# Attention and feed-forward phase reworked around row- and column-tiled matmuls, with PSUM and SBUF tiles regrouped

A Trainium2 kernel in Tile, reviewed for correctness before it was run.

## The reference

~~~python
import numpy as np
import jax
import jax.numpy as jnp
def _softmax(x, axis=-1):
    return jax.nn.softmax(x, axis=axis)
def _gelu(x):
    return jax.nn.gelu(x, approximate=True)
def _silu(x):
    return jax.nn.silu(x)
def _sigmoid(x):
    return jax.nn.sigmoid(x)
def _layernorm(x, axis=-1, eps=1e-5):
    m = jnp.mean(x, axis=axis, keepdims=True)
    v = jnp.var(x, axis=axis, keepdims=True)
    return (x - m) / jnp.sqrt(v + eps)
def _scatter_add(tgt, idx, src, axis=0):
    return tgt.at[idx].add(src)
def _segment_sum(src, seg, n):
    return jax.ops.segment_sum(src, seg, n)
kernel_name = 'mk_conv_attn_hybrid_d2_conv_nchw384_bd3b13'
def setup_inputs(seed: int = 0):
    np.random.seed(seed)
    _w = jnp.asarray
    def _rec_inputs():
        import jax
        import jax.numpy as jnp
        _gk = jax.random.key(seed)
        x = -0.0005963 + 1.001 * jax.random.normal(jax.random.fold_in(_gk, 1), (8, 384, 32, 32), jnp.float32)
        return x
    x = _rec_inputs()
    def _L0_conv_setup():
        import jax, jax.numpy as jnp
        import numpy as np
        D_STATE = 16
        D_CONV = 4
        def rmsnorm(x, w, eps=1e-06):
            return x * jax.lax.rsqrt(jnp.mean(x * x, axis=-1, keepdims=True) + eps) * w
        def silu(x):
            return x * jax.nn.sigmoid(x)
        def mamba(x, in_proj_w, conv1d_w, conv1d_b, x_proj_w, dt_proj_w, dt_proj_b, A_log, D_param, out_proj_w):
            B, L, C = x.shape
            dt_rank = dt_proj_w.shape[1]
            xz = jnp.einsum('blc,ec->ble', x, in_proj_w)
            u, z = jnp.split(xz, 2, axis=-1)
            uc = jax.lax.conv_general_dilated(u.transpose(0, 2, 1), conv1d_w[:, None, :], (1,), [(D_CONV - 1, 0)], dimension_numbers=('NCH', 'OIH', 'NCH'), feature_group_count=C)
            u = silu((uc + conv1d_b[None, :, None]).transpose(0, 2, 1))
            x_dbl = jnp.einsum('blc,ec->ble', u, x_proj_w)
            dt, Bm, Cm = jnp.split(x_dbl, [dt_rank, dt_rank + D_STATE], axis=-1)
            delta = jax.nn.softplus(jnp.einsum('blr,dr->bld', dt, dt_proj_w) + dt_proj_b)
            A = -jnp.exp(A_log)
            deltaA = jnp.exp(delta[..., None] * A)
            deltaBu = (delta * u)[..., None] * Bm[:, :, None, :]
            def step(h, inp):
                dA, dBu, c = inp
                h = dA * h + dBu
                return (h, jnp.einsum('bdn,bn->bd', h, c))
            h0 = jnp.zeros((B, C, D_STATE), x.dtype)
            _, ys = jax.lax.scan(step, h0, (deltaA.transpose(1, 0, 2, 3), deltaBu.transpose(1, 0, 2, 3), Cm.transpose(1, 0, 2)))
            y = ys.transpose(1, 0, 2) + u * D_param
            y = y * silu(z)
            return jnp.einsum('bld,od->blo', y, out_proj_w)
        key = jax.random.key(seed)
        ks = jax.random.split(key, 10)
        B, C, H, W = (8, 384, 32, 32)
        dt_rank = 24
        s = 0.02
        f32 = jnp.float32
        return {'x': jax.random.normal(ks[0], (B, C, H, W), f32), 'norm_w': jnp.ones((C,), f32), 'in_proj_w': jax.random.normal(ks[1], (2 * C, C), f32) * s, 'conv1d_w': jax.random.normal(ks[2], (C, D_CONV), f32) * 0.2, 'conv1d_b': jnp.zeros((C,), f32), 'x_proj_w': jax.random.normal(ks[3], (dt_rank + 2 * D_STATE, C), f32) * s, 'dt_proj_w': jax.random.normal(ks[4], (C, dt_rank), f32) * 0.1, 'dt_proj_b': jax.random.uniform(ks[5], (C,), f32, -4.0, -2.0), 'A_log': jnp.log(jnp.tile(jnp.arange(1, D_STATE + 1, dtype=f32), (C, 1))), 'D_param': jnp.ones((C,), f32), 'out_proj_w': jax.random.normal(ks[6], (C, C), f32) * s, 'scale_mod': jnp.full((1,), 0.25, f32), 'dw_w': jax.random.normal(ks[7], (C, 3, 3), f32) * 0.1, 'dw_b': jnp.zeros((C,), f32), 'res_scale': jnp.full((1,), 0.5, f32)}
    _L0_conv_all = _L0_conv_setup()
    _L0_conv_in = {k: v for k, v in _L0_conv_all.items() if k in ('norm_w', 'in_proj_w', 'conv1d_w', 'conv1d_b', 'x_proj_w', 'dt_proj_w', 'dt_proj_b', 'A_log', 'D_param', 'out_proj_w', 'scale_mod', 'dw_w', 'dw_b', 'res_scale', )}
    del _L0_conv_all
    def _L1_attn_setup():
        import jax, jax.numpy as jnp
        import numpy as np
        B, T, C = (4, 2048, 384)
        NUM_HEADS, HEAD_SIZE = (6, 64)
        key = jax.random.key(seed)
        ks = jax.random.split(key, 6)
        s = 1.0 / np.sqrt(C)
        return {'x': jax.random.normal(ks[0], (B, T, C), dtype=jnp.float32), 'Wq': jax.random.normal(ks[1], (C, NUM_HEADS * HEAD_SIZE), dtype=jnp.float32) * s, 'bq': jnp.zeros((NUM_HEADS * HEAD_SIZE,), dtype=jnp.float32), 'Wk': jax.random.normal(ks[2], (C, NUM_HEADS * HEAD_SIZE), dtype=jnp.float32) * s, 'bk': jnp.zeros((NUM_HEADS * HEAD_SIZE,), dtype=jnp.float32), 'Wv': jax.random.normal(ks[3], (C, NUM_HEADS * HEAD_SIZE), dtype=jnp.float32) * s, 'bv': jnp.zeros((NUM_HEADS * HEAD_SIZE,), dtype=jnp.float32), 'Wo': jax.random.normal(ks[4], (NUM_HEADS * HEAD_SIZE, C), dtype=jnp.float32) * s, 'bo': jnp.zeros((C,), dtype=jnp.float32)}
    _L1_attn_all = _L1_attn_setup()
    _L1_attn_in = {k: v for k, v in _L1_attn_all.items() if k in ('Wq', 'bq', 'Wk', 'bk', 'Wv', 'bv', 'Wo', 'bo', )}
    del _L1_attn_all
    def _L1_ffn_setup():
        import jax, jax.numpy as jnp
        import numpy as np
        D_MODEL = 384
        D_FF = 1536
        key = jax.random.key(seed)
        k_x, k1, k2, k3, k4 = jax.random.split(key, 5)
        std = 0.02
        return {'x': jax.random.normal(k_x, (16, 2048, D_MODEL), dtype=jnp.float32), 'c_fc_1': std * jax.random.normal(k1, (1536, 32), dtype=jnp.float32), 'c_fc_2': std * jax.random.normal(k2, (1, 12), dtype=jnp.float32), 'c_proj_1': std * jax.random.normal(k3, (32, 1536), dtype=jnp.float32), 'c_proj_2': std * jax.random.normal(k4, (12, 1), dtype=jnp.float32)}
    _L1_ffn_all = _L1_ffn_setup()
    _L1_ffn_in = {k: v for k, v in _L1_ffn_all.items() if k in ('c_fc_1', 'c_fc_2', 'c_proj_1', 'c_proj_2', )}
    del _L1_ffn_all
    return {
        "x": x,
        "L0_conv_norm_w": _L0_conv_in["norm_w"],
        "L0_conv_in_proj_w": _L0_conv_in["in_proj_w"],
        "L0_conv_conv1d_w": _L0_conv_in["conv1d_w"],
        "L0_conv_conv1d_b": _L0_conv_in["conv1d_b"],
        "L0_conv_x_proj_w": _L0_conv_in["x_proj_w"],
        "L0_conv_dt_proj_w": _L0_conv_in["dt_proj_w"],
        "L0_conv_dt_proj_b": _L0_conv_in["dt_proj_b"],
        "L0_conv_A_log": _L0_conv_in["A_log"],
        "L0_conv_D_param": _L0_conv_in["D_param"],
        "L0_conv_out_proj_w": _L0_conv_in["out_proj_w"],
        "L0_conv_scale_mod": _L0_conv_in["scale_mod"],
        "L0_conv_dw_w": _L0_conv_in["dw_w"],
        "L0_conv_dw_b": _L0_conv_in["dw_b"],
        "L0_conv_res_scale": _L0_conv_in["res_scale"],
        "L1_attn_Wq": _L1_attn_in["Wq"],
        "L1_attn_bq": _L1_attn_in["bq"],
        "L1_attn_Wk": _L1_attn_in["Wk"],
        "L1_attn_bk": _L1_attn_in["bk"],
        "L1_attn_Wv": _L1_attn_in["Wv"],
        "L1_attn_bv": _L1_attn_in["bv"],
        "L1_attn_Wo": _L1_attn_in["Wo"],
        "L1_attn_bo": _L1_attn_in["bo"],
        "L1_ffn_c_fc_1": _L1_ffn_in["c_fc_1"],
        "L1_ffn_c_fc_2": _L1_ffn_in["c_fc_2"],
        "L1_ffn_c_proj_1": _L1_ffn_in["c_proj_1"],
        "L1_ffn_c_proj_2": _L1_ffn_in["c_proj_2"],
    }
def reference(x, L0_conv_norm_w, L0_conv_in_proj_w, L0_conv_conv1d_w, L0_conv_conv1d_b, L0_conv_x_proj_w, L0_conv_dt_proj_w, L0_conv_dt_proj_b, L0_conv_A_log, L0_conv_D_param, L0_conv_out_proj_w, L0_conv_scale_mod, L0_conv_dw_w, L0_conv_dw_b, L0_conv_res_scale, L1_attn_Wq, L1_attn_bq, L1_attn_Wk, L1_attn_bk, L1_attn_Wv, L1_attn_bv, L1_attn_Wo, L1_attn_bo, L1_ffn_c_fc_1, L1_ffn_c_fc_2, L1_ffn_c_proj_1, L1_ffn_c_proj_2):
    import jax
    import jax.numpy as jnp
    def _L0_conv_ref(x, norm_w, in_proj_w, conv1d_w, conv1d_b, x_proj_w, dt_proj_w, dt_proj_b, A_log, D_param, out_proj_w, scale_mod, dw_w, dw_b, res_scale):
        import jax, jax.numpy as jnp
        import numpy as np
        D_STATE = 16
        D_CONV = 4
        def rmsnorm(x, w, eps=1e-06):
            return x * jax.lax.rsqrt(jnp.mean(x * x, axis=-1, keepdims=True) + eps) * w
        def silu(x):
            return x * jax.nn.sigmoid(x)
        def mamba(x, in_proj_w, conv1d_w, conv1d_b, x_proj_w, dt_proj_w, dt_proj_b, A_log, D_param, out_proj_w):
            B, L, C = x.shape
            dt_rank = dt_proj_w.shape[1]
            xz = jnp.einsum('blc,ec->ble', x, in_proj_w)
            u, z = jnp.split(xz, 2, axis=-1)
            uc = jax.lax.conv_general_dilated(u.transpose(0, 2, 1), conv1d_w[:, None, :], (1,), [(D_CONV - 1, 0)], dimension_numbers=('NCH', 'OIH', 'NCH'), feature_group_count=C)
            u = silu((uc + conv1d_b[None, :, None]).transpose(0, 2, 1))
            x_dbl = jnp.einsum('blc,ec->ble', u, x_proj_w)
            dt, Bm, Cm = jnp.split(x_dbl, [dt_rank, dt_rank + D_STATE], axis=-1)
            delta = jax.nn.softplus(jnp.einsum('blr,dr->bld', dt, dt_proj_w) + dt_proj_b)
            A = -jnp.exp(A_log)
            deltaA = jnp.exp(delta[..., None] * A)
            deltaBu = (delta * u)[..., None] * Bm[:, :, None, :]
            def step(h, inp):
                dA, dBu, c = inp
                h = dA * h + dBu
                return (h, jnp.einsum('bdn,bn->bd', h, c))
            h0 = jnp.zeros((B, C, D_STATE), x.dtype)
            _, ys = jax.lax.scan(step, h0, (deltaA.transpose(1, 0, 2, 3), deltaBu.transpose(1, 0, 2, 3), Cm.transpose(1, 0, 2)))
            y = ys.transpose(1, 0, 2) + u * D_param
            y = y * silu(z)
            return jnp.einsum('bld,od->blo', y, out_proj_w)
        B, C, H, W = x.shape
        x_cl = x.transpose(0, 2, 3, 1)
        xn_cl = rmsnorm(x_cl, norm_w)
        x_norm = xn_cl.transpose(0, 3, 1, 2)
        x_flat = xn_cl.reshape(B, H * W, C)
        mparams = (in_proj_w, conv1d_w, conv1d_b, x_proj_w, dt_proj_w, dt_proj_b, A_log, D_param, out_proj_w)
        fwd = mamba(x_flat, *mparams)
        bwd = jnp.flip(mamba(jnp.flip(x_flat, axis=1), *mparams), axis=1)
        g = (fwd + bwd) * scale_mod
        global_feat = g.reshape(B, H, W, C).transpose(0, 3, 1, 2)
        conv = jax.lax.conv_general_dilated(x_norm, dw_w[:, None, :, :], (1, 1), [(1, 1), (1, 1)], dimension_numbers=('NCHW', 'OIHW', 'NCHW'), feature_group_count=C)
        local_feat = jax.nn.sigmoid(conv + dw_b[None, :, None, None]) * x_norm
        return x + res_scale * (global_feat + local_feat)
    def _L1_attn_ref(x, Wq, bq, Wk, bk, Wv, bv, Wo, bo):
        import jax, jax.numpy as jnp
        import numpy as np
        B, T, C = (4, 2048, 384)
        NUM_HEADS, HEAD_SIZE = (6, 64)
        b, t, c = x.shape
        h, d = (NUM_HEADS, HEAD_SIZE)
        q = (x @ Wq + bq).reshape(b, t, h, d)
        k = (x @ Wk + bk).reshape(b, t, h, d)
        v = (x @ Wv + bv).reshape(b, t, h, d)
        scores = jnp.einsum('bthd,bshd->bhts', q, k) / jnp.sqrt(jnp.float32(d))
        causal = jnp.tril(jnp.ones((t, t), dtype=bool))
        scores = jnp.where(causal, scores, -jnp.inf)
        weights = jax.nn.softmax(scores, axis=-1)
        ctx = jnp.einsum('bhts,bshd->bthd', weights, v).reshape(b, t, h * d)
        return ctx @ Wo + bo
    def _L1_ffn_ref(x, c_fc_1, c_fc_2, c_proj_1, c_proj_2):
        import jax, jax.numpy as jnp
        import numpy as np
        D_MODEL = 384
        D_FF = 1536
        w_fc = jnp.kron(c_fc_1, c_fc_2)
        w_proj = jnp.kron(c_proj_1, c_proj_2)
        h = x @ w_fc.T
        h = jax.nn.gelu(h, approximate=False)
        out = h @ w_proj.T
        return out
    def _gn(v, G=32, eps=1e-5):
        B_, C_, H_, W_ = v.shape
        g = v.reshape(B_, G, C_ // G, H_, W_)
        m = jnp.mean(g, axis=(2, 3, 4), keepdims=True)
        s = jnp.var(g, axis=(2, 3, 4), keepdims=True)
        return ((g - m) / jnp.sqrt(s + eps)).reshape(v.shape)
    def _ln_c(v, eps=1e-6):
        m = jnp.mean(v, axis=1, keepdims=True)
        s = jnp.var(v, axis=1, keepdims=True)
        return (v - m) / jnp.sqrt(s + eps)
    def _ln_t(v, eps=1e-5):
        m = jnp.mean(v, axis=-1, keepdims=True)
        s = jnp.var(v, axis=-1, keepdims=True)
        return (v - m) / jnp.sqrt(s + eps)
    def _to_tokens(v):
        B_, C_, H_, W_ = v.shape
        return v.reshape(B_, C_, H_ * W_).transpose(0, 2, 1)
    def _from_tokens(t, like):
        B_, C_, H_, W_ = like.shape
        return t.transpose(0, 2, 1).reshape(B_, C_, H_, W_)
    x = _L0_conv_ref(x, L0_conv_norm_w, L0_conv_in_proj_w, L0_conv_conv1d_w, L0_conv_conv1d_b, L0_conv_x_proj_w, L0_conv_dt_proj_w, L0_conv_dt_proj_b, L0_conv_A_log, L0_conv_D_param, L0_conv_out_proj_w, L0_conv_scale_mod, L0_conv_dw_w, L0_conv_dw_b, L0_conv_res_scale)
    t = _to_tokens(x)
    t = t + _L1_attn_ref(_ln_t(t), L1_attn_Wq, L1_attn_bq, L1_attn_Wk, L1_attn_bk, L1_attn_Wv, L1_attn_bv, L1_attn_Wo, L1_attn_bo)
    t = t + _L1_ffn_ref(_ln_t(t), L1_ffn_c_fc_1, L1_ffn_c_fc_2, L1_ffn_c_proj_1, L1_ffn_c_proj_2)
    x = _from_tokens(t, x)
    return x
_drawn_inputs = setup_inputs
def setup_inputs(seed=0):
    import zlib
    import numpy as np
    out = dict(_drawn_inputs(seed))
    spreads = {'L0_conv_norm_w': (1.0, 0.2),
     'L0_conv_conv1d_b': (0.0, 0.1),
     'L0_conv_D_param': (1.0, 0.2),
     'L0_conv_dw_b': (0.0, 0.1),
     'L1_attn_bq': (0.0, 0.1),
     'L1_attn_bk': (0.0, 0.1),
     'L1_attn_bv': (0.0, 0.1),
     'L1_attn_bo': (0.0, 0.1)}
    factors = {}
    for name, (base, spread) in spreads.items():
        noise = np.random.default_rng([zlib.crc32(name.encode()), seed]).standard_normal(out[name].shape)
        drawn = base * np.exp(spread * noise) if base else spread * noise
        out[name] = jnp.asarray(drawn.astype(out[name].dtype))
    for name, factor in factors.items():
        out[name] = (out[name] * factor).astype(out[name].dtype)
    return out
~~~

## The kernel before

This version passed the check below.

~~~python
from contextlib import ExitStack
import concourse.bass as bass
import concourse.tile as tile
from concourse import mybir
from concourse._compat import with_exitstack
from concourse.masks import make_causal_mask, make_identity
F32 = mybir.dt.float32
AF = mybir.ActivationFunctionType
ALU = mybir.AluOpType
AX = mybir.AxisListType
PSUM = bass.MemoryType.PSUM
DRAM = bass.MemoryType.DRAM
P = 128
B, C, H, W = 8, 384, 32, 32
L = H * W
CT = C // P
HALF = 512
NH = L // HALF
RH = HALF // W
NS = 16
RANK = 24
NG = 2
XD = RANK + 2 * NS
HEADS, HD = 6, 64
FF = 1536
FT = FF // P
KI, KO = 32, 12
COLS = {}
_n = 0
for _name, _w in (
    ("norm_w", 1), ("conv1d_b", 1), ("dt_b", 1), ("D", 1), ("dw_b", 1),
    ("bq", 1), ("bk", 1), ("bo", 1), ("fc2", 1),
    ("conv1d_w", 4), ("dw_w", 9), ("A_log", NS),
):
    COLS[_name] = (_n, _w)
    _n += _w
NCOL = _n
@with_exitstack
def conv_attn_hybrid_kernel(
    ctx: ExitStack,
    tc: tile.TileContext,
    x: bass.AP,
    chan: bass.AP,
    in_wT: bass.AP,
    xp_wT: bass.AP,
    dt_wT: bass.AP,
    out_wT: bass.AP,
    scale_mod: bass.AP,
    res_scale: bass.AP,
    Wq: bass.AP,
    Wk: bass.AP,
    Wv: bass.AP,
    bv: bass.AP,
    Wo: bass.AP,
    fc1T: bass.AP,
    proj1T: bass.AP,
    proj2: bass.AP,
    out: bass.AP,
):
    nc = tc.nc
    const = ctx.enter_context(tc.tile_pool(name="const", bufs=1))
    dram = ctx.enter_context(tc.tile_pool(name="dram", bufs=1, space=DRAM))
    ident = const.tile([P, P], F32, name="ident")
    make_identity(nc, ident)
    ones = const.tile([P, P], F32, name="ones")
    nc.gpsimd.memset(ones, 1.0)
    eps6 = const.tile([P, 1], F32, name="eps6")
    nc.gpsimd.memset(eps6, 1e-6)
    eps5 = const.tile([P, 1], F32, name="eps5")
    nc.gpsimd.memset(eps5, 1e-5)
    cv = const.tile([P, CT, NCOL], F32, name="cv")
    nc.sync.dma_start(cv, chan.rearrange("(c p) k -> p c k", p=P))
    def col(name, c, k=0):
        i = COLS[name][0] + k
        return cv[:, c, i : i + 1]
    x1d = [dram.tile([C, L], F32, name=f"x1d_{b}", tag=f"x1d_{b}") for b in range(B)]
    def mm(out_, lhsT, rhs, first, last):
        nc.tensor.matmul(out_, lhsT=lhsT, rhs=rhs, start=first, stop=last)
    def rsqrt_mean(dst, ssum, eps):
        nc.scalar.activation(dst, ssum, AF.Ln, bias=eps, scale=1.0 / C)
        nc.scalar.activation(dst, dst, AF.Exp, scale=-0.5)
    with ExitStack() as s0:
        w0 = s0.enter_context(tc.tile_pool(name="w0", bufs=1))
        big = s0.enter_context(tc.tile_pool(name="big", bufs=1))
        unit = s0.enter_context(tc.tile_pool(name="unit", bufs=2))
        tmp = s0.enter_context(tc.tile_pool(name="tmp", bufs=4))
        scan = s0.enter_context(tc.tile_pool(name="scan", bufs=3))
        dsc = s0.enter_context(tc.tile_pool(name="dsc", bufs=3, space=DRAM))
        psm = s0.enter_context(tc.tile_pool(name="psm", bufs=5, space=PSUM))
        psy = s0.enter_context(tc.tile_pool(name="psy", bufs=1, space=PSUM))
        w_in = w0.tile([P, CT, 2 * C], F32, name="w_in")
        nc.sync.dma_start(w_in, in_wT.rearrange("(c p) e -> p c e", p=P))
        w_xp = w0.tile([P, CT, XD], F32, name="w_xp")
        nc.sync.dma_start(w_xp, xp_wT.rearrange("(c p) e -> p c e", p=P))
        w_dt = w0.tile([RANK, C], F32, name="w_dt")
        nc.sync.dma_start(w_dt, dt_wT)
        w_out = w0.tile([P, CT, C], F32, name="w_out")
        nc.sync.dma_start(w_out, out_wT.rearrange("(c p) e -> p c e", p=P))
        res = w0.tile([P, 1], F32, name="res")
        nc.sync.dma_start(res, res_scale.partition_broadcast(P))
        rsm = w0.tile([P, 1], F32, name="rsm")
        nc.sync.dma_start(rsm, scale_mod.partition_broadcast(P))
        nc.vector.tensor_mul(rsm, rsm, res)
        nA = w0.tile([P, CT, NS], F32, name="nA")
        a0 = COLS["A_log"][0]
        nc.scalar.activation(nA, cv[:, :, a0 : a0 + NS], AF.Exp)
        nc.vector.tensor_scalar_mul(nA, nA, -1.0)
        dg1 = w0.tile([P, CT, 4, P], F32, name="dg1")
        dg2 = w0.tile([P, CT, 9, P], F32, name="dg2")
        for c in range(CT):
            for k in range(4):
                nc.vector.tensor_scalar_mul(dg1[:, c, k, :], ident, col("conv1d_w", c, k))
            for k in range(9):
                nc.gpsimd.tensor_scalar_mul(dg2[:, c, k, :], ident, col("dw_w", c, k))
        def t2k(name):
            return tmp.tile([P, HALF], F32, tag="t2k", name=name)
        def t6k(name):
            return tmp.tile([P, CT, HALF], F32, tag="t6k", name=name, bufs=3)
        def ps(name, rows=P):
            return psm.tile([rows, HALF], F32, tag="m", name=name)
        def rows(t, c, hf, dy=0, dx=0):
            return t[:, c, 1 + hf * RH + dy : 1 + hf * RH + dy + RH, 1 + dx : 1 + dx + W]
        def grid(t):
            return t.rearrange("p (r w) -> p r w", w=W)
        def prepare(b, xp, ur):
            nc.gpsimd.memset(xp[:, :, 0 : H + 2 : H + 1, :], 0.0)
            nc.gpsimd.memset(xp[:, :, 1 : H + 1, 0 : W + 2 : W + 1], 0.0)
            nc.gpsimd.memset(ur[:, :, 0:3], 0.0)
            nc.gpsimd.memset(ur[:, :, L + 3 : L + 6], 0.0)
            xb = x[b].rearrange("(c p) h w -> p c (h w)", p=P)
            for hf in range(NH):
                xt = t6k(f"xt_{b}_{hf}")
                nc.sync.dma_start(xt, xb[:, :, hf * HALF : (hf + 1) * HALF])
                pss = ps(f"pss_{b}_{hf}")
                for c in range(CT):
                    sq = t2k(f"sq_{b}_{hf}_{c}")
                    nc.gpsimd.tensor_mul(sq, xt[:, c, :], xt[:, c, :])
                    mm(pss, ones, sq, c == 0, c == CT - 1)
                yield
                rs = t2k(f"rs_{b}_{hf}")
                rsqrt_mean(rs, pss, eps6)
                for c in range(CT):
                    nc.vector.scalar_tensor_tensor(
                        rows(xp, c, hf), grid(xt[:, c, :]), col("norm_w", c), grid(rs),
                        ALU.mult, ALU.mult,
                    )
                yield
                for m in range(CT):
                    pu = ps(f"pu_{b}_{hf}_{m}")
                    for c in range(CT):
                        mm(grid(pu), w_in[:, c, m * P : (m + 1) * P], rows(xp, c, hf), c == 0, c == CT - 1)
                    nc.scalar.copy(ur[:, m, 3 + hf * HALF : 3 + (hf + 1) * HALF], pu)
                    yield
        def unit_tiles(b, d, hf):
            n = f"{b}_{d}_{hf}"
            u = unit.tile([P, CT, HALF], F32, tag="u", name=f"u_{n}")
            de = unit.tile([P, CT, HALF], F32, tag="de", name=f"de_{n}")
            du = unit.tile([P, CT, HALF], F32, tag="du", name=f"du_{n}")
            bcd = dsc.tile([2 * NS, HALF], F32, tag="bcd", name=f"bcd_{n}")
            return u, de, du, bcd
        def unit_inputs(b, d, hf, ur, tiles):
            n = f"{b}_{d}_{hf}"
            u, de, du, bcd = tiles
            xd = unit.tile([XD, HALF], F32, tag="xd", name=f"xd_{n}")
            for c in range(CT):
                pc = ps(f"pc_{n}_{c}")
                for k in range(4):
                    o = hf * HALF + (k if d == 0 else 6 - k)
                    mm(pc, dg1[:, c, k, :], ur[:, c, o : o + HALF], k == 0, k == 3)
                nc.scalar.activation(u[:, c, :], pc, AF.Identity, bias=col("conv1d_b", c))
                yield
            nc.scalar.activation(u, u, AF.Silu)
            yield
            px = ps(f"px_{n}", XD)
            for c in range(CT):
                mm(px, w_xp[:, c, :], u[:, c, :], c == 0, c == CT - 1)
            nc.vector.tensor_copy(xd, px)
            nc.sync.dma_start(bcd, xd[RANK:XD, :])
            yield
            e = t6k(f"e_{n}")
            for c in range(CT):
                pd = ps(f"pd_{n}_{c}")
                mm(pd, w_dt[:, c * P : (c + 1) * P], xd[0:RANK, :], True, True)
                nc.scalar.activation(e[:, c, :], pd, AF.Abs, bias=col("dt_b", c))
                nc.vector.tensor_scalar(de[:, c, :], pd, col("dt_b", c), 0.0, ALU.add, ALU.max)
            yield
            nc.scalar.activation(e, e, AF.Exp, scale=-1.0)
            ln = t6k(f"ln_{n}")
            nc.scalar.activation(ln, e, AF.Ln, bias=ones[:, 0:1])
            nc.vector.tensor_scalar(du, e, 1.0, 1.0, ALU.add, ALU.subtract)
            nc.gpsimd.tensor_sub(du, e, du)
            yield
            nc.gpsimd.tensor_add(de, de, du)
            nc.vector.tensor_add(de, de, ln)
            nc.vector.tensor_mul(du, de, u)
            yield
        def selective_scan(b, d, hf, first, inputs, state, ysb, step):
            n = f"{b}_{d}_{hf}"
            u, de, du, bcd = inputs
            rev = slice(None, None, -1) if d else slice(None)
            end = 0 if d else HALF - 1
            src = bcd.rearrange("(a n) t -> a n t", a=2)
            py = [psy.tile([P, HALF], F32, tag=f"y{c}", name=f"py_{n}_{c}") for c in range(CT)]
            for g in range(NS // NG):
                bc = scan.tile([P, 2, NG, HALF], F32, tag="bc", name=f"bc_{n}_{g}")
                nc.sync.dma_start(bc, src[:, g * NG : (g + 1) * NG, :].partition_broadcast(P))
                for c in range(CT):
                    dA = scan.tile([P, NG, HALF], F32, tag="dA", name=f"dA_{n}_{g}_{c}")
                    h = scan.tile([P, NG, HALF], F32, tag="h", name=f"h_{n}_{g}_{c}", bufs=4)
                    for j in range(NG):
                        s = g * NG + j
                        nc.scalar.activation(dA[:, j, :], de[:, c, :], AF.Exp, scale=nA[:, c, s : s + 1])
                    nc.gpsimd.tensor_mul(
                        h, du[:, c, :].unsqueeze(1).to_broadcast([P, NG, HALF]), bc[:, 0]
                    )
                    for j in range(NG):
                        s = g * NG + j
                        nc.vector.tensor_tensor_scan(
                            h[:, j, rev], dA[:, j, rev], h[:, j, rev],
                            0.0 if first else state[:, c, s : s + 1],
                            ALU.mult, ALU.add,
                        )
                    if first:
                        nc.scalar.copy(
                            state[:, c, g * NG : (g + 1) * NG],
                            h[:, :, end : end + 1].rearrange("p n o -> p (n o)"),
                        )
                    nc.vector.tensor_mul(h, h, bc[:, 1])
                    if c == 0:
                        nc.gpsimd.tensor_add(h[:, 0, :], h[:, 0, :], h[:, 1, :])
                        mm(py[c], ident, h[:, 0, :], g == 0, g == NS // NG - 1)
                    else:
                        mm(py[c], ident, h[:, 0, :], g == 0, False)
                        mm(py[c], ident, h[:, 1, :], False, g == NS // NG - 1)
                    step()
            for c in range(CT):
                if d == 0:
                    nc.vector.scalar_tensor_tensor(
                        ysb[:, c, :], u[:, c, :], col("D", c), py[c], ALU.mult, ALU.add
                    )
                else:
                    yb = t2k(f"yb_{n}_{c}")
                    nc.vector.scalar_tensor_tensor(yb, u[:, c, :], col("D", c), py[c], ALU.mult, ALU.add)
                    nc.gpsimd.tensor_add(ysb[:, c, :], ysb[:, c, :], yb)
        def close(b, hf, xp, ysb):
            n = f"{b}_{hf}"
            z = t6k(f"z_{n}")
            for m in range(CT):
                pz = ps(f"pz_{n}_{m}")
                for c in range(CT):
                    mm(grid(pz), w_in[:, c, C + m * P : C + (m + 1) * P], rows(xp, c, hf), c == 0, c == CT - 1)
                nc.scalar.copy(z[:, m, :], pz)
                yield
            nc.scalar.activation(z, z, AF.Silu)
            nc.vector.tensor_mul(ysb, ysb, z)
            lf = t6k(f"lf_{n}")
            for m in range(CT):
                pw = ps(f"pw_{n}_{m}")
                for k in range(9):
                    mm(grid(pw), dg2[:, m, k, :], rows(xp, m, hf, k // 3 - 1, k % 3 - 1), k == 0, k == 8)
                    if k % 3 == 2:
                        yield
                nc.scalar.activation(lf[:, m, :], pw, AF.Identity, bias=col("dw_b", m))
            nc.scalar.activation(lf, lf, AF.Sigmoid)
            yield
            for m in range(CT):
                xr = t2k(f"xr_{n}_{m}")
                nc.sync.dma_start(
                    xr, x[b, m * P : (m + 1) * P].rearrange("p h w -> p (h w)")[:, hf * HALF : (hf + 1) * HALF]
                )
                nc.vector.tensor_mul(grid(lf[:, m, :]), grid(lf[:, m, :]), rows(xp, m, hf))
                nc.vector.scalar_tensor_tensor(xr, lf[:, m, :], res, xr, ALU.mult, ALU.add)
                pg = ps(f"pg_{n}_{m}")
                for c in range(CT):
                    mm(pg, w_out[:, c, m * P : (m + 1) * P], ysb[:, c, :], c == 0, c == CT - 1)
                nc.vector.scalar_tensor_tensor(xr, pg, rsm, xr, ALU.mult, ALU.add)
                nc.sync.dma_start(x1d[b][m * P : (m + 1) * P, hf * HALF : (hf + 1) * HALF], xr)
                yield
        def image_tiles(b):
            xp = big.tile([P, CT, H + 2, W + 2], F32, tag="xp", name=f"xp_{b}", bufs=2)
            ur = big.tile([P, CT, L + 6], F32, tag="ur", name=f"ur_{b}")
            return xp, ur
        n_prepare, n_unit, n_close = 10, 8, 16
        n_steps = NS // NG * CT
        class Beside:
            def __init__(self):
                self.gens, self.total, self.done, self.steps = [], 0, 0, 0
            def add(self, gen, n):
                self.gens.append(gen)
                self.total += n
            def one(self):
                while self.gens:
                    try:
                        next(self.gens[0])
                        return
                    except StopIteration:
                        self.gens.pop(0)
            def step(self):
                self.steps += 1
                while self.done * n_steps < self.total * self.steps:
                    self.one()
                    self.done += 1
            def finish(self):
                while self.gens:
                    self.one()
        order = [(b, d, hf) for b in range(B) for d, hf in ((0, 0), (0, 1), (1, 1), (1, 0))]
        image = image_tiles(0)
        nxt = unit_tiles(*order[0])
        beside = Beside()
        beside.add(prepare(0, *image), n_prepare)
        beside.add(unit_inputs(*order[0], image[1], nxt), n_unit)
        beside.finish()
        waiting = None
        for i, (b, d, hf) in enumerate(order):
            cur = nxt
            beside = Beside()
            if waiting is not None:
                beside.add(waiting, n_close)
                waiting = None
            if i % 4 == 0:
                xp = image[0]
                ysb = [
                    big.tile([P, CT, HALF], F32, tag="ysb", name=f"ysb_{b}_{k}", bufs=2) for k in range(NH)
                ]
            if i % 2 == 0:
                state = unit.tile([P, CT, NS], F32, tag="state", name=f"state_{b}_{d}")
            if i + 1 < len(order):
                if i % 4 == 3:
                    image = image_tiles(b + 1)
                    beside.add(prepare(b + 1, *image), n_prepare)
                nxt = unit_tiles(*order[i + 1])
                beside.add(unit_inputs(*order[i + 1], image[1], nxt), n_unit)
            selective_scan(b, d, hf, i % 2 == 0, cur, state, ysb[hf], beside.step)
            beside.finish()
            if d == 1:
                waiting = close(b, hf, xp, ysb[hf])
        for _ in waiting:
            pass
    w1 = ctx.enter_context(tc.tile_pool(name="w1", bufs=1))
    tok = ctx.enter_context(tc.tile_pool(name="tok", bufs=2))
    att = ctx.enter_context(tc.tile_pool(name="att", bufs=2))
    sm = ctx.enter_context(tc.tile_pool(name="sm", bufs=6))
    pss_ = ctx.enter_context(tc.tile_pool(name="pss", bufs=2, space=PSUM))
    pst_ = ctx.enter_context(tc.tile_pool(name="pst", bufs=2, space=PSUM))
    psc_ = ctx.enter_context(tc.tile_pool(name="psc", bufs=2, space=PSUM))
    wts = {}
    for name, src in (("q", Wq), ("k", Wk), ("v", Wv), ("o", Wo)):
        wts[name] = w1.tile([P, CT, C], F32, name=f"w_{name}")
        nc.sync.dma_start(wts[name], src.rearrange("(c p) e -> p c e", p=P))
    bvb = w1.tile([P, C], F32, name="bvb")
    nc.sync.dma_start(bvb, bv.partition_broadcast(P))
    w_fc1 = w1.tile([KI, FF], F32, name="w_fc1")
    nc.sync.dma_start(w_fc1, fc1T)
    w_p1 = w1.tile([P, FT, KI], F32, name="w_p1")
    nc.sync.dma_start(w_p1, proj1T.rearrange("(f p) i -> p f i", p=P))
    neg = w1.tile([P, P], F32, name="neg")
    make_causal_mask(nc, neg, mask_val=-1e30)
    kr1 = w1.tile([P, CT, KI], F32, name="kr1")
    for c in range(CT):
        nc.vector.tensor_scalar_mul(kr1[:, c, :], ones[:, 0:KI], col("fc2", c))
    kr2 = w1.tile([KI, C], F32, name="kr2")
    nc.sync.dma_start(kr2, proj2.partition_broadcast(KI))
    nc.gpsimd.affine_select(
        kr1, kr1, pattern=[[P, CT], [-KO, KI]], compare_op=ALU.is_ge, fill=0.0, base=0, channel_multiplier=1
    )
    nc.gpsimd.affine_select(
        kr1, kr1, pattern=[[-P, CT], [KO, KI]], compare_op=ALU.is_ge, fill=0.0, base=KO - 1, channel_multiplier=-1
    )
    nc.gpsimd.affine_select(
        kr2, kr2, pattern=[[1, C]], compare_op=ALU.is_ge, fill=0.0, base=0, channel_multiplier=-KO
    )
    nc.gpsimd.affine_select(
        kr2, kr2, pattern=[[-1, C]], compare_op=ALU.is_ge, fill=0.0, base=KO - 1, channel_multiplier=KO
    )
    def wide(name, rows=P):
        return pss_.tile([rows, L], F32, tag="s", name=name)
    def halves():
        return [slice(hf * HALF, (hf + 1) * HALF) for hf in range(NH)]
    def layernorm(dst, src, n):
        pm = wide(f"pm_{n}")
        for hs in halves():
            for c in range(CT):
                mm(pm[:, hs], ones, src[:, c, hs], c == 0, c == CT - 1)
        for c in range(CT):
            nc.vector.scalar_tensor_tensor(dst[:, c, :], pm, -1.0 / C, src[:, c, :], ALU.mult, ALU.add)
        pv = wide(f"pv_{n}")
        sqs = []
        for c in range(CT):
            sq = att.tile([P, L], F32, tag="w4k", name=f"lsq_{n}_{c}", bufs=5)
            nc.scalar.activation(sq, dst[:, c, :], AF.Square)
            sqs.append(sq)
        for hs in halves():
            for c in range(CT):
                mm(pv[:, hs], ones, sqs[c][:, hs], c == 0, c == CT - 1)
        rs = att.tile([P, L], F32, tag="w4k", name=f"lrs_{n}", bufs=5)
        rsqrt_mean(rs, pv, eps5)
        for c in range(CT):
            nc.gpsimd.tensor_mul(dst[:, c, :], dst[:, c, :], rs)
    def start(b):
        x1 = tok.tile([P, CT, L], F32, tag="x1", name=f"x1_{b}")
        nc.sync.dma_start(x1, x1d[b].rearrange("(c p) t -> p c t", p=P))
        xn = tok.tile([P, CT, L], F32, tag="xn", name=f"xn_{b}")
        layernorm(xn, x1, f"a{b}")
        qT = tok.tile([P, CT, L], F32, tag="qT", name=f"qT_{b}", bufs=1)
        kT = tok.tile([P, CT, L], F32, tag="kT", name=f"kT_{b}", bufs=1)
        v = tok.tile([P, L // P, C], F32, tag="v", name=f"v_{b}", bufs=1)
        for m in range(CT):
            for w, dst in (("q", qT), ("k", kT)):
                pq = wide(f"p{w}_{b}_{m}")
                for hs in halves():
                    for c in range(CT):
                        mm(pq[:, hs], wts[w][:, c, m * P : (m + 1) * P], xn[:, c, hs], c == 0, c == CT - 1)
                if w == "q":
                    nc.vector.tensor_scalar(
                        dst[:, m, :], pq, col("bq", m), HD**-0.5, ALU.add, ALU.mult
                    )
                else:
                    nc.scalar.activation(dst[:, m, :], pq, AF.Identity, bias=col("bk", m))
        for t in range(L // P):
            pv = psc_.tile([P, HALF], F32, tag="c", name=f"pvv_{b}_{t}")
            for c in range(CT):
                mm(pv[:, 0:C], xn[:, c, t * P : (t + 1) * P], wts["v"][:, c, :], c == 0, c == CT - 1)
            nc.vector.tensor_add(v[:, t, :], pv[:, 0:C], bvb)
        return x1, qT, kT, v
    def attend(b, hp, hf, qT, kT, v, cT):
        pc = psc_.tile([P, HALF], F32, tag="c", name=f"pc_{b}_{hp}_{hf}")
        nq = HALF // P
        for hh in range(2):
            r = slice(hh * HD, (hh + 1) * HD)
            head = 2 * hp + hh
            n = f"{b}_{head}_{hf}"
            pT = att.tile([P, L // P, nq, P], F32, tag="pT", name=f"pT_{n}")
            for qi in range(nq):
                i = hf * nq + qi
                nk = (i + 1) * P
                s = wide(f"s_{n}_{qi}")
                for k0 in range(0, nk, HALF):
                    k1 = min(nk, k0 + HALF)
                    diag = k1 == nk
                    mm(s[:, k0:k1], qT[r, hp, i * P : nk], kT[r, hp, k0:k1], True, not diag)
                    if diag:
                        mm(s[:, i * P : nk], ident, neg, False, True)
                nmax = sm.tile([P, 1], F32, tag="nmax", name=f"nmax_{n}_{qi}")
                nc.vector.tensor_reduce(nmax, s[:, 0:nk], AX.X, ALU.max, negate=True)
                p = att.tile([P, L], F32, tag="w4k", name=f"p_{n}_{qi}", bufs=5)
                den = sm.tile([P, 1], F32, tag="den", name=f"den_{n}_{qi}")
                nc.scalar.activation(p[:, 0:nk], s[:, 0:nk], AF.Exp, bias=nmax, accum_out=den)
                nc.vector.reciprocal(den, den)
                nc.gpsimd.tensor_scalar(p[:, 0:nk], p[:, 0:nk], den, 1.0, ALU.mult, ALU.mult)
                for j0 in range(0, i + 1, 4):
                    j1 = min(i + 1, j0 + 4)
                    t = pst_.tile([P, 4, P], F32, tag="t", name=f"t_{n}_{qi}_{j0}")
                    for j in range(j0, j1):
                        nc.tensor.transpose(t[:, j - j0, :], p[:, j * P : (j + 1) * P], ident)
                    if j0 == 0:
                        nc.vector.tensor_copy(pT[:, j0:j1, qi, :], t[:, 0 : j1 - j0, :])
                    else:
                        nc.scalar.copy(pT[:, j0:j1, qi, :], t[:, 0 : j1 - j0, :])
            nj = (hf + 1) * nq
            for j in range(nj):
                q0 = max(0, j - hf * nq)
                mm(
                    pc[r, q0 * P : HALF],
                    v[:, j, head * HD : (head + 1) * HD],
                    pT[:, j, q0:nq, :].rearrange("p q t -> p (q t)"),
                    j == 0,
                    j == nj - 1,
                )
        nc.scalar.copy(cT[:, hp, hf * HALF : (hf + 1) * HALF], pc)
    def project(b, x1, cT):
        for m in range(CT):
            po = wide(f"po_{b}_{m}")
            for hs in halves():
                for c in range(CT):
                    mm(po[:, hs], wts["o"][:, c, m * P : (m + 1) * P], cT[:, c, hs], c == 0, c == CT - 1)
            nc.vector.scalar_tensor_tensor(x1[:, m, :], po, col("bo", m), x1[:, m, :], ALU.add, ALU.add)
    def feed_forward(b, x1):
        xn = tok.tile([P, CT, L], F32, tag="xn", name=f"xn2_{b}")
        layernorm(xn, x1, f"f{b}")
        y = att.tile([KI, L], F32, tag="y", name=f"y_{b}", bufs=1)
        py = wide(f"pyf_{b}", KI)
        for hs in halves():
            for c in range(CT):
                mm(py[:, hs], kr1[:, c, :], xn[:, c, hs], c == 0, c == CT - 1)
        nc.vector.tensor_copy(y, py)
        pz = [psc_.tile([KI, HALF], F32, tag="c", name=f"pzf_{b}_{hf}") for hf in range(NH)]
        for f in range(FT):
            ph = wide(f"ph_{b}_{f}")
            for hs in halves():
                mm(ph[:, hs], w_fc1[:, f * P : (f + 1) * P], y[:, hs], True, True)
            g = att.tile([P, L], F32, tag="w4k", name=f"g_{b}_{f}", bufs=5)
            nc.scalar.activation(g, ph, AF.Gelu)
            for hf, hs in enumerate(halves()):
                mm(pz[hf], w_p1[:, f, :], g[:, hs], f == 0, f == FT - 1)
        z = att.tile([KI, L], F32, tag="y", name=f"zf_{b}", bufs=1)
        for hf, hs in enumerate(halves()):
            nc.vector.tensor_copy(z[:, hs], pz[hf])
        ob = out[b].rearrange("(c p) h w -> c p (h w)", p=P)
        for m in range(CT):
            pe = wide(f"pe_{b}_{m}")
            for hs in halves():
                mm(pe[:, hs], kr2[:, m * P : (m + 1) * P], z[:, hs], True, True)
            nc.vector.tensor_add(x1[:, m, :], pe, x1[:, m, :])
            nc.sync.dma_start(ob[m], x1[:, m, :])
    for b in range(B):
        x1, qT, kT, v = start(b)
        cT = tok.tile([P, CT, L], F32, tag="xn", name=f"cT_{b}")
        for hp in range(HEADS // 2):
            for hf in range(NH):
                attend(b, hp, hf, qT, kT, v, cT)
        project(b, x1, cT)
        feed_forward(b, x1)
def _layout(i):
    import numpy as np
    g = {k: np.asarray(a) for k, a in i.items()}
    l0, at, ff = "L0_conv_", "L1_attn_", "L1_ffn_"
    cols = {
        "norm_w": g[l0 + "norm_w"],
        "conv1d_b": g[l0 + "conv1d_b"],
        "dt_b": g[l0 + "dt_proj_b"],
        "D": g[l0 + "D_param"],
        "dw_b": g[l0 + "dw_b"],
        "bq": g[at + "bq"],
        "bk": g[at + "bk"],
        "bo": g[at + "bo"],
        "fc2": np.tile(g[ff + "c_fc_2"].reshape(-1), KI),
        "conv1d_w": g[l0 + "conv1d_w"],
        "dw_w": g[l0 + "dw_w"].reshape(C, 9),
        "A_log": g[l0 + "A_log"],
    }
    chan = np.concatenate([cols[k].reshape(C, w) for k, (_, w) in COLS.items()], axis=1)
    return {
        "x": g["x"],
        "chan": chan,
        "in_wT": g[l0 + "in_proj_w"].T,
        "xp_wT": g[l0 + "x_proj_w"].T,
        "dt_wT": g[l0 + "dt_proj_w"].T,
        "out_wT": g[l0 + "out_proj_w"].T,
        "scale_mod": g[l0 + "scale_mod"],
        "res_scale": g[l0 + "res_scale"],
        "Wq": g[at + "Wq"],
        "Wk": g[at + "Wk"],
        "Wv": g[at + "Wv"],
        "bv": g[at + "bv"],
        "Wo": g[at + "Wo"],
        "fc1T": g[ff + "c_fc_1"].T,
        "proj1T": g[ff + "c_proj_1"].T,
        "proj2": np.tile(g[ff + "c_proj_2"].reshape(-1), KI),
    }
_OUT = ((B, C, H, W), "float32")
def kernel(**inputs):
    import numpy as np
    import concourse.bacc as bacc
    from concourse.bass_utils import run_bass_kernel_spmd
    nc = bacc.Bacc("TRN2", target_bir_lowering=False, num_devices=1)
    arrays, args = {}, []
    for name, a in _layout(inputs).items():
        a = np.ascontiguousarray(a)
        arrays[f"in_{name}"] = a
        args.append(nc.dram_tensor(f"in_{name}", a.shape, mybir.dt.from_np(a.dtype), kind="ExternalInput").ap())
    args.append(nc.dram_tensor("out_0", _OUT[0], mybir.dt.from_np(np.dtype(_OUT[1])), kind="ExternalOutput").ap())
    with tile.TileContext(nc) as tc:
        conv_attn_hybrid_kernel(tc, *args)
    r = run_bass_kernel_spmd(nc, [arrays], core_ids=[0])
    return r.results[0]["out_0"]
~~~

## The change

The second phase is rewritten so that small-contraction matmuls can run side by side in the PE array. `attend` handles both heads of a pair together: the 64-row score matmuls of the two heads go to different row groups and different PSUM banks, and their context matmuls go to different column groups of one bank. The feed-forward replicates the 32-row Kronecker factor over four partition groups, so that `w_fc1`, `y` and `pz` use all 128 partitions, and `kr2` sums the four partial results. PSUM becomes three two-bank `pair` tiles plus two single-bank tiles.

~~~diff
--- before.py
+++ after.py
@@ -24,8 +24,9 @@
 HEADS, HD = 6, 64
 FF = 1536
 FT = FF // P
 KI, KO = 32, 12
+RG = P // KI
 COLS = {}
 _n = 0
 for _name, _w in (
     ("norm_w", 1), ("conv1d_b", 1), ("dt_b", 1), ("D", 1), ("dw_b", 1),
@@ -339,42 +340,46 @@
     w1 = ctx.enter_context(tc.tile_pool(name="w1", bufs=1))
     tok = ctx.enter_context(tc.tile_pool(name="tok", bufs=2))
     att = ctx.enter_context(tc.tile_pool(name="att", bufs=2))
     sm = ctx.enter_context(tc.tile_pool(name="sm", bufs=6))
-    pss_ = ctx.enter_context(tc.tile_pool(name="pss", bufs=2, space=PSUM))
-    pst_ = ctx.enter_context(tc.tile_pool(name="pst", bufs=2, space=PSUM))
+    psp_ = ctx.enter_context(tc.tile_pool(name="psp", bufs=3, space=PSUM))
     psc_ = ctx.enter_context(tc.tile_pool(name="psc", bufs=2, space=PSUM))
     wts = {}
     for name, src in (("q", Wq), ("k", Wk), ("v", Wv), ("o", Wo)):
         wts[name] = w1.tile([P, CT, C], F32, name=f"w_{name}")
         nc.sync.dma_start(wts[name], src.rearrange("(c p) e -> p c e", p=P))
     bvb = w1.tile([P, C], F32, name="bvb")
     nc.sync.dma_start(bvb, bv.partition_broadcast(P))
-    w_fc1 = w1.tile([KI, FF], F32, name="w_fc1")
-    nc.sync.dma_start(w_fc1, fc1T)
+    w_fc1 = w1.tile([P, FT // RG, P], F32, name="w_fc1")
+    for r in range(RG):
+        nc.sync.dma_start(
+            w_fc1[r * KI : (r + 1) * KI], fc1T.rearrange("i (a r e) -> r i a e", r=RG, e=P)[r]
+        )
     w_p1 = w1.tile([P, FT, KI], F32, name="w_p1")
     nc.sync.dma_start(w_p1, proj1T.rearrange("(f p) i -> p f i", p=P))
     neg = w1.tile([P, P], F32, name="neg")
     make_causal_mask(nc, neg, mask_val=-1e30)
-    kr1 = w1.tile([P, CT, KI], F32, name="kr1")
+    kr1 = w1.tile([P, CT, RG, KI], F32, name="kr1")
     for c in range(CT):
-        nc.vector.tensor_scalar_mul(kr1[:, c, :], ones[:, 0:KI], col("fc2", c))
-    kr2 = w1.tile([KI, C], F32, name="kr2")
-    nc.sync.dma_start(kr2, proj2.partition_broadcast(KI))
-    nc.gpsimd.affine_select(
-        kr1, kr1, pattern=[[P, CT], [-KO, KI]], compare_op=ALU.is_ge, fill=0.0, base=0, channel_multiplier=1
-    )
-    nc.gpsimd.affine_select(
-        kr1, kr1, pattern=[[-P, CT], [KO, KI]], compare_op=ALU.is_ge, fill=0.0, base=KO - 1, channel_multiplier=-1
-    )
-    nc.gpsimd.affine_select(
-        kr2, kr2, pattern=[[1, C]], compare_op=ALU.is_ge, fill=0.0, base=0, channel_multiplier=-KO
-    )
-    nc.gpsimd.affine_select(
-        kr2, kr2, pattern=[[-1, C]], compare_op=ALU.is_ge, fill=0.0, base=KO - 1, channel_multiplier=KO
-    )
-    def wide(name, rows=P):
-        return pss_.tile([rows, L], F32, tag="s", name=name)
+        nc.vector.tensor_scalar_mul(kr1[:, c], ones.rearrange("p (r i) -> p r i", i=KI), col("fc2", c))
+        for base, sign in ((c * P, 1), (KO - 1 - c * P, -1)):
+            nc.gpsimd.affine_select(
+                kr1[:, c], kr1[:, c], pattern=[[0, RG], [-sign * KO, KI]], compare_op=ALU.is_ge, fill=0.0,
+                base=base, channel_multiplier=sign,
+            )
+    kr2 = w1.tile([P, C], F32, name="kr2")
+    nc.sync.dma_start(kr2, proj2.partition_broadcast(P))
+    for r in range(RG):
+        k2 = kr2[r * KI : (r + 1) * KI]
+        for base, sign in ((0, 1), (KO - 1, -1)):
+            nc.gpsimd.affine_select(
+                k2, k2, pattern=[[sign, C]], compare_op=ALU.is_ge, fill=0.0, base=base,
+                channel_multiplier=-sign * KO,
+            )
+    def pair(name):
+        return psp_.tile([P, 2, HALF], F32, tag="s", name=name)
+    def wide(name):
+        return pair(name).rearrange("p a t -> p (a t)")
     def halves():
         return [slice(hf * HALF, (hf + 1) * HALF) for hf in range(NH)]
     def layernorm(dst, src, n):
         pm = wide(f"pm_{n}")
@@ -424,46 +429,63 @@
         return x1, qT, kT, v
     def attend(b, hp, hf, qT, kT, v, cT):
         pc = psc_.tile([P, HALF], F32, tag="c", name=f"pc_{b}_{hp}_{hf}")
         nq = HALF // P
-        for hh in range(2):
-            r = slice(hh * HD, (hh + 1) * HD)
-            head = 2 * hp + hh
-            n = f"{b}_{head}_{hf}"
-            pT = att.tile([P, L // P, nq, P], F32, tag="pT", name=f"pT_{n}")
-            for qi in range(nq):
-                i = hf * nq + qi
-                nk = (i + 1) * P
-                s = wide(f"s_{n}_{qi}")
-                for k0 in range(0, nk, HALF):
-                    k1 = min(nk, k0 + HALF)
-                    diag = k1 == nk
-                    mm(s[:, k0:k1], qT[r, hp, i * P : nk], kT[r, hp, k0:k1], True, not diag)
-                    if diag:
-                        mm(s[:, i * P : nk], ident, neg, False, True)
-                nmax = sm.tile([P, 1], F32, tag="nmax", name=f"nmax_{n}_{qi}")
-                nc.vector.tensor_reduce(nmax, s[:, 0:nk], AX.X, ALU.max, negate=True)
-                p = att.tile([P, L], F32, tag="w4k", name=f"p_{n}_{qi}", bufs=5)
-                den = sm.tile([P, 1], F32, tag="den", name=f"den_{n}_{qi}")
-                nc.scalar.activation(p[:, 0:nk], s[:, 0:nk], AF.Exp, bias=nmax, accum_out=den)
-                nc.vector.reciprocal(den, den)
-                nc.gpsimd.tensor_scalar(p[:, 0:nk], p[:, 0:nk], den, 1.0, ALU.mult, ALU.mult)
+        n = f"{b}_{hp}_{hf}"
+        top, bottom = slice(0, HD), slice(HD, P)
+        pT = att.tile([P, 2, L // P, nq, P], F32, tag="pT", name=f"pT_{n}")
+        for qi in range(nq):
+            i = hf * nq + qi
+            nk = (i + 1) * P
+            segs = [(k0, min(nk, k0 + HALF)) for k0 in range(0, nk, HALF)]
+            ss = []
+            nmax = sm.tile([P, 2, 2], F32, tag="nmax", name=f"nmax_{n}_{qi}")
+            for g, (k0, k1) in enumerate(segs):
+                s = pair(f"s_{n}_{qi}_{g}")
+                ss.append(s)
+                diag = k1 == nk
+                for hh, r in enumerate((top, bottom)):
+                    mm(s[:, hh, 0 : k1 - k0], qT[r, hp, i * P : nk], kT[r, hp, k0:k1], True, not diag)
+                if diag:
+                    for k, rs in enumerate(((bottom, top), (top, bottom))):
+                        for hh, r in enumerate(rs):
+                            mm(s[:, hh, i * P - k0 : k1 - k0], ident[r, :], neg[r, :], False, k == 1)
+                nc.vector.tensor_reduce(nmax[:, g, :], s[:, :, 0 : k1 - k0], AX.X, ALU.max, negate=True)
+            if len(segs) > 1:
+                nc.vector.tensor_tensor(nmax[:, 0, :], nmax[:, 0, :], nmax[:, 1, :], ALU.min)
+            den = sm.tile([P, 2, 2], F32, tag="den", name=f"den_{n}_{qi}")
+            p = att.tile([P, 2, L], F32, tag="w8k", name=f"p_{n}_{qi}", bufs=3)
+            for hh in range(2):
+                for g, (k0, k1) in enumerate(segs):
+                    nc.scalar.activation(
+                        p[:, hh, k0:k1], ss[g][:, hh, 0 : k1 - k0], AF.Exp, bias=nmax[:, 0, hh : hh + 1],
+                        accum_out=den[:, g, hh : hh + 1],
+                    )
+            if len(segs) > 1:
+                nc.vector.tensor_add(den[:, 0, :], den[:, 0, :], den[:, 1, :])
+            nc.vector.reciprocal(den[:, 0, :], den[:, 0, :])
+            for hh in range(2):
+                nc.gpsimd.tensor_scalar(
+                    p[:, hh, 0:nk], p[:, hh, 0:nk], den[:, 0, hh : hh + 1], 1.0, ALU.mult, ALU.mult
+                )
                 for j0 in range(0, i + 1, 4):
                     j1 = min(i + 1, j0 + 4)
-                    t = pst_.tile([P, 4, P], F32, tag="t", name=f"t_{n}_{qi}_{j0}")
+                    t = psc_.tile([P, 4, P], F32, tag="c", name=f"t_{n}_{hh}_{qi}_{j0}")
                     for j in range(j0, j1):
-                        nc.tensor.transpose(t[:, j - j0, :], p[:, j * P : (j + 1) * P], ident)
+                        nc.tensor.transpose(t[:, j - j0, :], p[:, hh, j * P : (j + 1) * P], ident)
                     if j0 == 0:
-                        nc.vector.tensor_copy(pT[:, j0:j1, qi, :], t[:, 0 : j1 - j0, :])
+                        nc.vector.tensor_copy(pT[:, hh, j0:j1, qi, :], t[:, 0 : j1 - j0, :])
                     else:
-                        nc.scalar.copy(pT[:, j0:j1, qi, :], t[:, 0 : j1 - j0, :])
-            nj = (hf + 1) * nq
-            for j in range(nj):
-                q0 = max(0, j - hf * nq)
+                        nc.scalar.copy(pT[:, hh, j0:j1, qi, :], t[:, 0 : j1 - j0, :])
+        nj = (hf + 1) * nq
+        for j in range(nj):
+            q0 = max(0, j - hf * nq)
+            for hh, r in enumerate((top, bottom)):
+                head = 2 * hp + hh
                 mm(
                     pc[r, q0 * P : HALF],
                     v[:, j, head * HD : (head + 1) * HD],
-                    pT[:, j, q0:nq, :].rearrange("p q t -> p (q t)"),
+                    pT[:, hh, j, q0:nq, :].rearrange("p q t -> p (q t)"),
                     j == 0,
                     j == nj - 1,
                 )
         nc.scalar.copy(cT[:, hp, hf * HALF : (hf + 1) * HALF], pc)
@@ -476,26 +498,31 @@
             nc.vector.scalar_tensor_tensor(x1[:, m, :], po, col("bo", m), x1[:, m, :], ALU.add, ALU.add)
     def feed_forward(b, x1):
         xn = tok.tile([P, CT, L], F32, tag="xn", name=f"xn2_{b}")
         layernorm(xn, x1, f"f{b}")
-        y = att.tile([KI, L], F32, tag="y", name=f"y_{b}", bufs=1)
-        py = wide(f"pyf_{b}", KI)
+        y = att.tile([P, L], F32, tag="y", name=f"y_{b}", bufs=1)
+        py = wide(f"pyf_{b}")
         for hs in halves():
             for c in range(CT):
-                mm(py[:, hs], kr1[:, c, :], xn[:, c, hs], c == 0, c == CT - 1)
+                mm(py[:, hs], kr1[:, c].rearrange("p r i -> p (r i)"), xn[:, c, hs], c == 0, c == CT - 1)
         nc.vector.tensor_copy(y, py)
-        pz = [psc_.tile([KI, HALF], F32, tag="c", name=f"pzf_{b}_{hf}") for hf in range(NH)]
-        for f in range(FT):
-            ph = wide(f"ph_{b}_{f}")
-            for hs in halves():
-                mm(ph[:, hs], w_fc1[:, f * P : (f + 1) * P], y[:, hs], True, True)
-            g = att.tile([P, L], F32, tag="w4k", name=f"g_{b}_{f}", bufs=5)
-            nc.scalar.activation(g, ph, AF.Gelu)
-            for hf, hs in enumerate(halves()):
-                mm(pz[hf], w_p1[:, f, :], g[:, hs], f == 0, f == FT - 1)
-        z = att.tile([KI, L], F32, tag="y", name=f"zf_{b}", bufs=1)
+        z = att.tile([P, L], F32, tag="y2", name=f"zf_{b}", bufs=1)
         for hf, hs in enumerate(halves()):
-            nc.vector.tensor_copy(z[:, hs], pz[hf])
+            pz = psc_.tile([P, HALF], F32, tag="c", name=f"pzf_{b}_{hf}")
+            for a in range(FT // RG):
+                for r0 in range(0, RG, 2):
+                    ph = pair(f"ph_{b}_{hf}_{a}_{r0}")
+                    for r in (r0, r0 + 1):
+                        rows_ = slice(r * KI, (r + 1) * KI)
+                        mm(ph[:, r - r0, :], w_fc1[rows_, a, :], y[rows_, hs], True, True)
+                    g = att.tile([P, 2, HALF], F32, tag="g", name=f"g_{b}_{hf}_{a}_{r0}", bufs=3)
+                    nc.scalar.activation(g, ph, AF.Gelu)
+                    for r in (r0, r0 + 1):
+                        mm(
+                            pz[r * KI : (r + 1) * KI, :], w_p1[:, a * RG + r, :], g[:, r - r0, :], a == 0,
+                            a == FT // RG - 1,
+                        )
+            nc.vector.tensor_copy(z[:, hs], pz)
         ob = out[b].rearrange("(c p) h w -> c p (h w)", p=P)
         for m in range(CT):
             pe = wide(f"pe_{b}_{m}")
             for hs in halves():
~~~

## The check

The check is the build for the chip, then a run in the instruction-level simulator with its race detector on. The run must end, and the outputs must be finite and agree with the reference within bounds. The ways it can end:

A. it passes
B. a data race: two accesses to the same memory (SBUF, PSUM or DRAM) that nothing orders, a PSUM bank conflict among them
C. a semaphore race: a wait that different increments can meet, or an increment or clear that is not ordered with a wait and can change what the wait sees
D. deadlock or hang: instructions wait on each other for ever, whether the build finds the cycle, the simulator stops, or the run times out
E. NaN or inf turns up in an output or on the way
F. wrong values: finite, but they differ from the reference by more than the check allows
G. a read of memory that was never written or still holds another tile's data, or an access out of bounds
H. the build refuses the kernel: no space, an operand or instruction that the hardware rules do not allow, or a check of the builder such as low-precision accumulation
I. the chip stops the program with an error

## The review, before the run

**SBUF space (least trusted).** The tiles grew while most `bufs` counts stayed. Bytes per partition in phase 2, after the `s0` pools have closed:

- `const`: `ident` 512, `ones` 512, `cv` 456, two eps tiles; about 1,490.
- `w1`: four weights of 4,608 (18,432), then `bvb` 1,536, `w_fc1` 1,536, `w_p1` 1,536, `neg` 512, `kr1` 1,536, `kr2` 1,536. Total 26,624.
- `tok`: `x1` 12,288 × 2, `xn` 12,288 × 2, and `qT`, `kT`, `v` at 12,288 each. Total 86,016.
- `att`, declared with `bufs=2`:
  - `pT = att.tile([P, 2, L // P, nq, P], ...)` is 2·8·4·128·4 = 32,768. It has no `bufs` of its own, so two slots take 65,536.
  - `w8k` is 8,192 × 3 = 24,576.
  - `w4k` is still used by `layernorm` with `bufs=5`: 20,480.
  - `y` and `y2` take 4,096 each, and `g` takes 4,096 × 3 = 12,288.
  - Total 131,072.
- `sm`: a few hundred bytes.

The sum is about 245,500 bytes. The Trainium skill's page "SBUF — State Buffer" gives 224 KiB (229,376) per partition, about 208 KiB (212,992) after the descriptor scratch. The request exceeds both.

The old phase 2 needed about 175,000 bytes: `pT` 32,768, `w4k` 20,480, `y` 4,096, `w1` about 30,100. Phase 1 is unchanged at about 211,300 and fits. All phase-2 pools are open together, and a tag reserves `bufs` slots at its largest size, so nothing overlays `pT` with `g` or `w4k`. One `pT` slot instead of two would give about 212,800, which at best only just fits.

**PSUM space.** `psp` takes 3 × 2 banks and `psc` takes 2 × 1, which is exactly 8. The phase-1 PSUM pools are closed by then. Safe.

**PSUM slots.** At most two `pair` tiles are live in `ss`, against three slots. `pc` shares tag `"c"` with the transposes. Its first write comes after all of them, so it holds no slot while they run. No circular wait found.

**Accumulation groups.** `s[:, hh, ...]` gives each head its own bank, and only the score matmul has start set. The mask is added in two 64-row halves, `ident[r, :]` with `neg[r, :]`, which together give the full mask. `pc[r, ...]` interleaves two groups in partitions 0–63 and 64–127. `pz[r * KI : (r + 1) * KI, :]` keeps one group per quadrant. The page "PSUM — Partial Sum Buffer" makes groups in different quadrants independent, so one start does not disturb another.

**Row tiles on one bank.** The `(bottom, top), (top, bottom)` order puts a bottom-row mask for head 0 after head 1's bottom-row score matmul, so it does not start beside head 0's top-row write. This is a small risk, and mainly on hardware.

**Softmax.** `nmax` holds negated maxima, and `ALU.min` over the two segments gives the negated overall maximum. `den` sums the segments before the reciprocal. With one segment, index 1 is never read. Correct.

**Masked region.** `p[:, hh, 0:nk]` is fully written, since `segs` covers 0 to `nk`. The context matmul reads `pT` only from `q0`, so unwritten upper blocks are not read.

**Feed-forward layouts.** `"i (a r e) -> r i a e"` places f = 4a + r, which matches `w_p1[:, a * RG + r, :]`. The `kr1` bounds are c·128 + p − 12i ≥ 0 and 11 − c·128 − p + 12i ≥ 0, the old masks repeated over `RG`. Each 32-row group of `kr2` carries the same mask, provided the channel index counts from the slice's first partition. The final 128-row contraction sums the four partials.

**Ordering and semaphores.** All engine and DMA dependencies come from tile accesses. The change adds no hand-written waits or increments.

Chances: A 6%, B 1%, C 0.5%, D 1%, E 0.5%, F 1.5%, G 0.5%, H 88%, I 1%.

Forecast: H

## The result

The version was refused by the build.

~~~text
ValueError: Not enough space for pool "att" with 128 kb per partition, max_allocated=0 in MemoryType.SB. There was 96.3125 kb per partition left
  Pool allocated at kernel.py:342
  line 590, in kernel: conv_attn_hybrid_kernel(tc, *args)
~~~

## The repair

A later version passed the same check. Against the failing version:

~~~diff
--- before.py
+++ after.py
@@ -432,7 +432,7 @@
         nq = HALF // P
         n = f"{b}_{hp}_{hf}"
         top, bottom = slice(0, HD), slice(HD, P)
-        pT = att.tile([P, 2, L // P, nq, P], F32, tag="pT", name=f"pT_{n}")
+        pT = att.tile([P, 2, (hf + 1) * nq, nq, P], F32, tag=f"pT{hf}", name=f"pT_{n}", bufs=1)
         for qi in range(nq):
             i = hf * nq + qi
             nk = (i + 1) * P
@@ -446,14 +446,13 @@
                 for hh, r in enumerate((top, bottom)):
                     mm(s[:, hh, 0 : k1 - k0], qT[r, hp, i * P : nk], kT[r, hp, k0:k1], True, not diag)
                 if diag:
-                    for k, rs in enumerate(((bottom, top), (top, bottom))):
-                        for hh, r in enumerate(rs):
-                            mm(s[:, hh, i * P - k0 : k1 - k0], ident[r, :], neg[r, :], False, k == 1)
+                    for hh in range(2):
+                        mm(s[:, hh, i * P - k0 : k1 - k0], ident, neg, False, True)
                 nc.vector.tensor_reduce(nmax[:, g, :], s[:, :, 0 : k1 - k0], AX.X, ALU.max, negate=True)
             if len(segs) > 1:
                 nc.vector.tensor_tensor(nmax[:, 0, :], nmax[:, 0, :], nmax[:, 1, :], ALU.min)
             den = sm.tile([P, 2, 2], F32, tag="den", name=f"den_{n}_{qi}")
-            p = att.tile([P, 2, L], F32, tag="w8k", name=f"p_{n}_{qi}", bufs=3)
+            p = att.tile([P, 2, L], F32, tag="w8k", name=f"p_{n}_{qi}", bufs=2)
             for hh in range(2):
                 for g, (k0, k1) in enumerate(segs):
                     nc.scalar.activation(
@@ -514,7 +513,7 @@
                     for r in (r0, r0 + 1):
                         rows_ = slice(r * KI, (r + 1) * KI)
                         mm(ph[:, r - r0, :], w_fc1[rows_, a, :], y[rows_, hs], True, True)
-                    g = att.tile([P, 2, HALF], F32, tag="g", name=f"g_{b}_{hf}_{a}_{r0}", bufs=3)
+                    g = att.tile([P, 2, HALF], F32, tag="w4k", name=f"g_{b}_{hf}_{a}_{r0}", bufs=5)
                     nc.scalar.activation(g, ph, AF.Gelu)
                     for r in (r0, r0 + 1):
                         mm(
~~~

## Which parts matter

Each of these was run through the same check:

- the repair without its part at lines 449 to 451 (from `for k, rs in enumerate(((bottom, top), (top, bottom))):`) of the failing version: failed with a data race ("PsumBankConflict: PSUM bank conflict (core 0): PE WRITE(s_0_0_0_0_0_12788) and the earlier PE WRITE(s_0_0_0_0_0_12788) both use PSUM bank 2, partitions 0-31, and nothing orders them: the earlier instruction is PE instruction #2841 and engine PE is only synchronized with PE instructions through #2834. PSUM collision: two Tensor Engine matmuls from different row tiles (stationary operands at SBUF partitions 0 and 64, tiling mode 64x128) write the same PSUM bank quadrant (partitions 0-127 and 0-127) without ordering. The PE array runs different row tiles of")
- only the part of the repair at lines 435 to 435 (from `pT = att.tile([P, 2, L // P, nq, P], F32, tag="pT", name=f"pT_{n}")`) of the failing version: was refused by the build, as before
- only the part of the repair at lines 449 to 451 (from `for k, rs in enumerate(((bottom, top), (top, bottom))):`) of the failing version: was refused by the build, as before
- only the part of the repair at lines 456 to 456 (from `p = att.tile([P, 2, L], F32, tag="w8k", name=f"p_{n}_{qi}", bufs=3)`) of the failing version: was refused by the build, as before
- only the part of the repair at lines 517 to 517 (from `g = att.tile([P, 2, HALF], F32, tag="g", name=f"g_{b}_{hf}_{a}_{r0}", `) of the failing version: was refused by the build, as before
- the repair without its part at lines 435 to 435 (from `pT = att.tile([P, 2, L // P, nq, P], F32, tag="pT", name=f"pT_{n}")`) of the failing version: was refused by the build, as before

## Why

**The fault.** The new phase-2 tiles do not fit in SBUF. Pool `att` is opened with `bufs=2`, and a tag without its own `bufs` takes two slots of its largest tile. Bytes per partition for `att` in the failing version:

- `pT = att.tile([P, 2, L // P, nq, P], F32, tag="pT", ...)`: 2·8·4·128·4 = 32,768, two slots, 65,536.
- `p`, tag `"w8k"`, `bufs=3`: 8,192 each, 24,576.
- `"w4k"`, still used by `layernorm` with `bufs=5`: 20,480.
- `"y"` and `"y2"`: 4,096 each, 8,192.
- `g`, tag `"g"`, `bufs=3`: 4,096 each, 12,288.

The sum is 131,072 bytes, exactly the message's "128 kb per partition".

The pools opened before `att` and still open are `const` (about 1,490), `w1` (26,624) and `tok` (86,016), about 114,130 in all. The message says 96.3125 kb, or 98,624 bytes, was left. Added together, these come within about 250 bytes of the 208 KiB that the skill's SBUF page gives as usable. The small difference is not explained by anything shown; padding of the small tiles may be part of it. `att` was 57,344 bytes before the change: `pT` 32,768, `w4k` 20,480, `y` 4,096.

**What the repair does about space.** Three parts matter:

- Line 435 gives `pT` one tag per `hf`, one slot each, sized to the key blocks that exist: 16,384 + 32,768 = 49,152. This saves 16,384.
- Line 456 cuts `p` from three slots to two, saving 8,192.
- Line 517 moves `g` onto the existing `"w4k"` slots, saving 12,288.

The new total is 94,208 bytes (92 KiB), under 96.3125.

The runs agree with this arithmetic. Each part alone is refused: the totals are 112, 120 and 116 KiB for lines 435, 456 and 517. The repair without line 435 comes to 108 KiB and is refused too. Leaving out only line 456 would give 100 KiB, and only line 517, 104 KiB, so both should be refused as well (not run). The three together are a real cure: the pool now fits.

**The remaining part, lines 449 to 451.** It saves no SBUF and was refused when applied alone, so it has nothing to do with this refusal. It removes a second fault that the refusal hid. The repair without it builds, then fails with `PsumBankConflict`.

In the failing code each head's score matmul uses one 64-row half as its row tile. The first mask trip has `rs` = `(bottom, top)`. It therefore writes head 0's bank from rows 64–127 after that bank's score matmul wrote it from rows 0–63. Head 1's bank gets the mirror image. The second trip switches halves back.

The message names `s_0_0_0_0_0`, which by `pair(f"s_{n}_{qi}_{g}")` is b, hp, hf, qi and g all zero, the first score tile. It reports stationary operands at SBUF partitions 0 and 64, writing one bank with nothing ordering them. Which two of that tile's matmuls are meant is not settled.

The repair uses the full `ident` and `neg`, one 128-row matmul per head. No mask matmul is then a 64-row tile in the other half, and the check passes.

## On a chip

The refused build yields no program, and the request is not just a builder's preference: about 245,000 bytes per partition exceed the 224 KiB of physical SBUF on the skill's SBUF page. The hidden row-tile conflict could also do harm if two of those matmuls overlap in time: the skill's PSUM page reports that two TensorE writes from different row tiles of one tiling mode into one bank and quadrant raise error 1004 from four fp32 columns up, and the mask writes 128 columns.

## The review in hindsight

The forecast was right, and the deciding step was the per-tag sum of `att`. It noted that `pT` "has no `bufs` of its own, so two slots take 65,536", and its total of 131,072 bytes equals the message's 128 kb.

Two places were weaker. On the row tiles it said that the mask matmul "does not start beside head 0's top-row write" and called this "a small risk, and mainly on hardware". That assumed that one matmul in between orders two others. The run of the repair without its part at lines 449 to 451 shows a data race there. The code showed the pattern beforehand: the loop over `((bottom, top), (top, bottom))` writes each bank from both 64-row halves, and the code states no ordering between them; the run shows that none was added. The PSUM page names that pattern as a collision. It was not the first failure, so the letter stood.

The review also said that one `pT` slot "only just fits". By the tool's figure, `att` would then take 98,304 of 98,624 bytes, leaving 320 for `sm`. Its twelve 16-byte slots need 192 bytes unpadded, or 384 if each is padded to 32. Whether that builds is not settled (not run).

## What to carry to other kernels

When a change merges two heads or halves into one tile, recompute the whole pool as slot size times `bufs` for every tag, including tags that keep the pool's default and old tags still in use, and add every other open pool. When matmuls are split into row tiles, list for each PSUM bank and quadrant which row tiles write it; two row tiles of one tiling mode writing one bank and quadrant need ordering between them, and program order on the tensor engine did not satisfy the race detector here. A build refusal can hide a later fault, so go on reviewing past it.
